# Regrouping the rows that form a tile, with the matching row numbering of the batch and dense fallbacks

A Trainium2 kernel in raw Bass, reviewed for correctness before it was run.

## The reference

~~~python
import numpy as np
import jax
import jax.numpy as jnp
def _softmax(x, axis=-1):
    return jax.nn.softmax(x, axis=axis)
def _gelu(x):
    return jax.nn.gelu(x, approximate=True)
def _silu(x):
    return jax.nn.silu(x)
def _sigmoid(x):
    return jax.nn.sigmoid(x)
def _layernorm(x, axis=-1, eps=1e-5):
    m = jnp.mean(x, axis=axis, keepdims=True)
    v = jnp.var(x, axis=axis, keepdims=True)
    return (x - m) / jnp.sqrt(v + eps)
def _scatter_add(tgt, idx, src, axis=0):
    return tgt.at[idx].add(src)
def _segment_sum(src, seg, n):
    return jax.ops.segment_sum(src, seg, n)
kernel_name = 'mk_adj_preln_d1_adj_512_4799a3'
def setup_inputs(seed: int = 0):
    np.random.seed(seed)
    _w = jnp.asarray
    def _rec_inputs():
        import jax
        import jax.numpy as jnp
        _gk = jax.random.key(seed)
        x = -0.0002928 + 1 * jax.random.normal(jax.random.fold_in(_gk, 1), (8192, 512), jnp.float32)
        _a = jax.random.bernoulli(jax.random.fold_in(_gk, 2), 0.000488281, (8192, 8192))
        _a = jnp.logical_or(_a, jnp.swapaxes(_a, -1, -2))
        _a = jnp.logical_or(_a, jnp.eye(8192, dtype=bool))
        _af = _a.astype(jnp.float32)
        _af = _af * jax.random.uniform(jax.random.fold_in(_gk, 3), (8192, 8192), jnp.float32, 0.05, 5.41998)
        adj = _af
        return x, adj
    x, adj = _rec_inputs()
    def _L0_gnn_setup():
        import jax, jax.numpy as jnp
        import numpy as np
        N = 8192
        D = 512
        EPS = 1e-12
        key = jax.random.key(seed)
        k1, k2 = jax.random.split(key)
        cur = jax.random.normal(k1, (N, D), dtype=jnp.float32)
        incidence_m = jax.random.normal(k2, (N, N), dtype=jnp.float32)
        return {'cur': cur, 'incidence_m': incidence_m}
    _L0_gnn_all = _L0_gnn_setup()
    _L0_gnn_in = {k: v for k, v in _L0_gnn_all.items() if k in ()}
    del _L0_gnn_all
    return {
        "x": x,
        "adj": adj,
    }
def reference(x, adj):
    import jax
    import jax.numpy as jnp
    def _L0_gnn_ref(cur, incidence_m):
        import jax, jax.numpy as jnp
        import numpy as np
        N = 8192
        D = 512
        EPS = 1e-12
        mask = incidence_m > 0
        head = jax.lax.stop_gradient(mask.astype(incidence_m.dtype))
        head = head / jnp.maximum(jnp.sqrt(jnp.sum(head * head, axis=-1, keepdims=True)), EPS)
        inc = incidence_m + head
        edge_fea = inc @ cur
        edge_degree = jnp.sum(inc, axis=-1, keepdims=True)
        return edge_fea / edge_degree
    h = jnp.maximum(_layernorm(x, axis=-1), 0.0)
    x = x + _L0_gnn_ref(h, adj)
    return x
_drawn_inputs = setup_inputs
def setup_inputs(seed=0):
    import zlib
    import numpy as np
    out = dict(_drawn_inputs(seed))
    spreads = {}
    factors = {}
    for name, (base, spread) in spreads.items():
        noise = np.random.default_rng([zlib.crc32(name.encode()), seed]).standard_normal(out[name].shape)
        drawn = base * np.exp(spread * noise) if base else spread * noise
        out[name] = jnp.asarray(drawn.astype(out[name].dtype))
    for name, factor in factors.items():
        out[name] = (out[name] * factor).astype(out[name].dtype)
    return out
~~~

## The kernel before

This version passed the check below.

Parts that the change does not touch are left out, as marked.

~~~python
import concourse.bass as bass
from concourse import mybir
from contextlib import ExitStack
P = 128
def add_graph_layer(nc, x, adj, out):
    fp32 = mybir.dt.float32
    bf16 = mybir.dt.bfloat16
    u32 = mybir.dt.uint32
    ALU = mybir.AluOpType
    ACT = mybir.ActivationFunctionType
    AX = mybir.AxisListType
    N, D = x.shape
    TILES = N // P
    EPS_NORM = 1e-5
    HALF = N // 2
    CHUNKS = 4
    CW = HALF // CHUNKS
    UP = 2.0 ** 100
    DOWN = 2.0 ** -100
    SPLIT = 2.0 ** 50
    LEAST = 2.0 ** -24
    MOST = 2.0 ** 24
    ZERO = 2.0 ** -100
    CAND = 8 * CHUNKS
    OWN = 2 * CHUNKS
    SPILL = CAND - OWN
    EXTRA = 4
    PLACES = EXTRA * P
    SKIP = 16384.0
    PAY = 3 * SPILL
    PARTS = N // CW
    B_CAND = 8 * PARTS
    B_SPILL = B_CAND - OWN
    B_PAY = 3 * B_SPILL
    ROWS = 4
    LN = N // (P * ROWS)
    BATCH = TILES
    KB = N // P
    HCH = 8
    NCH = KB // HCH
    x_ln = x.rearrange("(c p j) d -> c p j d", p=P, j=ROWS)
    x_t = x.rearrange("(t p) d -> t p d", p=P)
    out_t = out.rearrange("(t p) d -> t p d", p=P)
    adj_t = adj.rearrange("(t p) n -> t p n", p=P)
    adj_h = adj.rearrange("(t p) (h c) -> t p h c", p=P, h=2)
    ctx = ExitStack()
    with ctx:
        def sb(name, shape, dt):
            return ctx.enter_context(nc.sbuf_tensor(name, shape, dt))
        def sem(name):
            return ctx.enter_context(nc.semaphore(name))
        h = nc.dram_tensor("h_scratch", [N, D], fp32, kind="Internal").ap()
        h_ln = h.rearrange("(c p j) d -> c p j d", p=P, j=ROWS)
        h_blk = h.rearrange("(c k p) d -> c p k d", p=P, k=HCH)
        A = sb("adj_tile", [P, 2, N], fp32)
        F = sb("folded", [P, CHUNKS, CW], fp32)
        G = sb("gathered_rows", [P, 2 * (OWN + EXTRA), D], fp32)
        diag = sb("diag", [P, 2, OWN, P], fp32)
        W = sb("spill_matrix", [P, 2, EXTRA, P], fp32)
        junk = sb("junk", [P, 2, 2 * CW], bf16)
        xres = sb("x_residual", [P, 2, D], fp32)
        osb = sb("out_tile", [P, 2, D], fp32)
        ident = sb("ident", [P, P], fp32)
        ones = sb("ones", [P, 1], fp32)
        tri = sb("lanes_before", [P, P], fp32)
        differ = sb("half_difference", [P, P], bf16)
        last_half = sb("last_lane_half", [P, 1], fp32)
        zero_unit = sb("zero_unit", [P, 1], fp32)
        count_eps = sb("count_eps", [P, 1], fp32)
        placeno = sb("place_number", [P, PLACES], fp32)
        place1 = sb("place_plus_half", [P, EXTRA], fp32)
        placed = sb("place_plus_one", [P, EXTRA], fp32)
        base_own = sb("slot_base", [P, 2, OWN], fp32)
        base_spill = sb("minus_spill_base", [P, SPILL], fp32)
        b_base_spill = sb("minus_batch_base", [P, B_SPILL], fp32)
        row_left = sb("skip_minus_row", [P, TILES], fp32)
        tile1 = sb("tile_plus_one", [P, TILES], fp32)
        cv = sb("cand_word", [P, 2, B_CAND], fp32)
        ci = sb("cand_index", [P, 2, B_CAND], u32)
        ge = sb("right_half", [P, B_CAND], fp32)
        low = sb("left_word", [P, B_CAND], fp32)
        val = sb("cand_value", [P, B_CAND], fp32)
        pos_all = sb("cand_sign", [P, 2, B_CAND], fp32)
        active = sb("row_active", [P, 1], fp32)
        cola = sb("column_if_any", [P, B_CAND], fp32)
        colb = sb("column_less_base", [P, B_CAND], fp32)
        idx = sb("slot_column", [P, 2, OWN], u32)
        rank = sb("spill_rank", [P, 2, B_SPILL], fp32)
        root = sb("root", [P, 2], fp32)
        head = sb("head", [P, 1], fp32)
        inc = sb("inc", [P, B_CAND], fp32)
        rdeg = sb("inv_degree", [P, 1], fp32)
        wpay = sb("weights_and_payload", [P, 2, OWN + B_PAY], fp32)
        minus_off = sb("half_minus_offset", [P, 2], fp32)
        reach = sb("from_first_place", [P, PLACES], bf16)
        owner = sb("owner", [P, PLACES], fp32)
        hit = sb("own_entry", [P, EXTRA, SPILL], fp32)
        b_hit = sb("batch_entry", [P, 2, B_SPILL], fp32)
        b_taken = sb("batch_taken", [P, 2, 2, B_SPILL], fp32)
        taken = sb("taken", [P, EXTRA, 2, SPILL], fp32)
        entry = sb("entry", [P, 2, EXTRA, 2], fp32)
        spidx = sb("spill_column", [P, 2, EXTRA], u32)
        q_all = sb("zero_units", [P, TILES + 1, 4], fp32)
        right_all = sb("right_counts", [P, TILES + 1], fp32)
        cnt_all = sb("counts", [P, TILES + 1], fp32)
        deg_all = sb("degrees", [P, TILES + 1], fp32)
        end_all = sb("spill_end", [P, TILES + 1], fp32)
        z_left = sb("zeros_left", [P, TILES], fp32)
        z_right = sb("zeros_right", [P, TILES], fp32)
        well = sb("tests_passed", [P, TILES], fp32)
        bad = sb("bad_rows", [P, TILES], fp32)
        bad_cnt = sb("bad_in_lane", [P, 1], fp32)
        bad_rank = sb("bad_rank", [P, TILES], fp32)
        bad_pay = sb("bad_payload", [P, 3, TILES], fp32)
        bad_hit = sb("bad_hit", [P, TILES], fp32)
        bad_taken = sb("bad_taken", [P, 2, TILES], fp32)
        bad_entry = sb("bad_entry", [P, 2], fp32)
        bad_row = sb("bad_row_number", [P, 1], u32)
        b_well = sb("batch_tests", [P, 8], fp32)
        b_mark = sb("batch_marks", [P, TILES], fp32)
        badk = sb("bad_key", [1, TILES], fp32)
        badl = sb("bad_list", [1, TILES], fp32)
        badu = sb("bad_list_int", [1, TILES], u32)
        badn = sb("bad_number", [1, 1], fp32)
        badnu = sb("bad_number_int", [1, 1], u32)
        st = sb("ln_stats", [P, 2, ROWS, 6], fp32)
        mv = sb("ln_mean_var", [P, 2, ROWS, 2], fp32)
        ve = sb("ln_var_eps", [P, 2, ROWS], fp32)
        sd = sb("ln_std", [P, 2, ROWS], fp32)
        rs = sb("ln_rstd", [P, 2, ROWS], fp32)
        nb = sb("ln_bias", [P, 2, ROWS], fp32)
        incT = sb("inc_T", [P, 2, P], fp32)
        dcnt = sb("dense_count", [P, 1], fp32)
        drt = sb("dense_root", [P, 1], fp32)
        dhd = sb("dense_head", [P, 1], fp32)
        ddeg = sb("dense_degree", [P, 1], fp32)
        drd = sb("dense_inv_degree", [P, 1], fp32)
        def xin(b):
            return G[:, ROWS * b:ROWS * (b + 1), :]
        def hst(b):
            return G[:, ROWS * (4 + b):ROWS * (5 + b), :]
        def slot(b, s):
            return G[:, (OWN + EXTRA) * b + s, :]
        def chunk(b, j):
            return A[:, b, 2 * CW * j:2 * CW * (j + 1)].rearrange("p (h c) -> p h c", h=2)
        def cands(t):
            return B_CAND if t == BATCH else CAND
        def by_rank(ap, t):
            return ap[:, 0:cands(t)].rearrange("p (s e) -> p e s", e=8)
        def ranked(ap, t):
            return ap[:, 0:cands(t)].rearrange("p (e s) -> p e s", e=8)
        def spilled(ap, t):
            return ap[:, OWN:cands(t)]
        def pos(t):
            return pos_all[:, t % 2]
        def less(t):
            b = 1 if t == BATCH else t % 2
            return minus_off[:, b:b + 1]
        def paid(t, k):
            n = cands(t) - OWN
            return wpay[:, t % 2, OWN + k * n:OWN + (k + 1) * n]
        def spill_total(t):
            return rank[:, t % 2, cands(t) - OWN - 1:cands(t) - OWN]
        acc = [ctx.enter_context(nc.psum_tensor(f"acc{b}", [P, D], fp32)) for b in range(3)]
        poff = ctx.enter_context(nc.psum_tensor("poff", [P, 512], fp32))
        powner = ctx.enter_context(nc.psum_tensor("powner", [P, PLACES], fp32))
        pbrought = ctx.enter_context(nc.psum_tensor("pbrought", [P, 512], fp32))
        pturned = ctx.enter_context(nc.psum_tensor("pturned", [P, PLACES], fp32))
        ptr = [ctx.enter_context(nc.psum_tensor("ptr", [P, 512], fp32)), pturned]
        pdense = powner
        const_step = sem("const_step")
        passed = sem("passed")
        consts_set = sem("consts_set")
        ln_loaded = [sem(f"ln_loaded{b}") for b in range(4)]
        ln_stat = sem("ln_stat")
        ln_aggr = sem("ln_aggr")
        ln_var = sem("ln_var")
        ln_root = sem("ln_root")
        ln_rstd = sem("ln_rstd")
        ln_scaled = sem("ln_scaled")
        ln_done = sem("ln_done")
        h_stored = [sem(f"h_stored{b}") for b in range(2)]
        adj_loaded = [[sem(f"adj_loaded{b}{j}") for j in range(CHUNKS)] for b in range(2)]
        x_loaded = [sem(f"x_loaded{b}") for b in range(2)]
        checked = sem("checked")
        folded = sem("folded")
        vals_found = sem("vals_found")
        idx_found = sem("idx_found")
        halves_told = sem("halves_told")
        low_ready = sem("low_ready")
        val_ready = sem("val_ready")
        signs_ready = sem("signs_ready")
        ranks_ready = sem("ranks_ready")
        cola_ready = sem("cola_ready")
        colb_ready = sem("colb_ready")
        idx_ready = sem("idx_ready")
        col_paid = sem("col_paid")
        root_ready = sem("root_ready")
        head_ready = sem("head_ready")
        inc_ready = sem("inc_ready")
        rdeg_ready = sem("rdeg_ready")
        weights_ready = sem("weights_ready")
        places_paid = sem("places_paid")
        offset_ready = sem("offset_ready")
        minus_ready = sem("minus_ready")
        end_ready = sem("end_ready")
        reach_ready = sem("reach_ready")
        owner_found = sem("owner_found")
        owner_ready = sem("owner_ready")
        brought = sem("brought")
        turned = sem("turned")
        hit_ready = sem("hit_ready")
        taken_ready = sem("taken_ready")
        entry_ready = sem("entry_ready")
        spidx_ready = sem("spidx_ready")
        w_ready = sem("w_ready")
        diag_ready = sem("diag_ready")
        own_gathered = [[sem(f"own_gathered{b}{g}") for g in range(2)] for b in range(2)]
        spill_gathered = [sem(f"spill_gathered{b}") for b in range(2)]
        own_done = sem("own_done")
        acc_ready = sem("acc_ready")
        out_ready = sem("out_ready")
        out_stored = [sem(f"out_stored{b}") for b in range(2)]
        halves_set = sem("halves_set")
        bad_step = sem("bad_step")
        bad_counted = sem("bad_counted")
        bad_offset = sem("bad_offset")
        bad_paid = sem("bad_paid")
        bad_brought = sem("bad_brought")
        bad_entered = sem("bad_entered")
        bad_listed = sem("bad_listed")
        batch_adj = sem("batch_adj")
        batch_x = sem("batch_x")
        batch_stored = sem("batch_stored")
        bad_marked = sem("bad_marked")
        bad_summed = sem("bad_summed")
        list_step = sem("list_step")
        list_ready = sem("list_ready")
        d_adj = sem("d_adj")
        d_x = sem("d_x")
        d_h = [sem(f"d_h{b}") for b in range(2)]
        d_step = sem("d_step")
        d_count = sem("d_count")
        d_root = sem("d_root")
        d_inc = sem("d_inc")
        d_tr = sem("d_tr")
        d_copied = sem("d_copied")
        d_mm = sem("d_mm")
        d_out = sem("d_out")
        d_stored = sem("d_stored")
        def turn(t):
            return t // 2 + 1
        block = ctx.enter_context(nc.Block())
        @block.sync
        def _(sp):
            def ln_load(c):
                if c >= 4:
                    sp.wait_ge(ln_done, c - 3)
                sp.dma_start(xin(c % 4), x_ln[c]).then_inc(ln_loaded[c % 4], 16)
            def ln_store(c):
                sp.wait_ge(ln_done, c + 1)
                sp.dma_start(h_ln[c], hst(c % 2)).then_inc(h_stored[c % 2], 16)
            def load_chunk(t, j):
                if t >= 2:
                    sp.wait_ge(folded, CHUNKS * (t - 2) + j + 1)
                    sp.wait_ge(checked, 4 * (t - 2) + 2 * (j // 2) + 2)
                sp.dma_start(chunk(t % 2, j), adj_h[t, :, :, CW * j:CW * (j + 1)]).then_inc(adj_loaded[t % 2][j], 16)
            def load_x(t):
                if t >= 2:
                    sp.wait_ge(own_done, t - 1)
                sp.dma_start(xres[:, t % 2], x_t[t]).then_inc(x_loaded[t % 2], 16)
            def store_tile(t):
                sp.wait_ge(out_ready, t + 1)
                sp.dma_start(out_t[t], osb[:, t % 2]).then_inc(out_stored[t % 2], 16)
            for c in range(4):
                ln_load(c)
            for c in range(4, LN):
                ln_store(c - 4)
                ln_load(c)
            load_chunk(0, 0)
            for c in range(LN - 4, LN):
                ln_store(c)
                if c < LN - 1:
                    load_chunk(0, c - (LN - 4) + 1)
            for j in range(CHUNKS):
                load_chunk(1, j)
            load_x(0)
            load_x(1)
            for t in range(TILES):
                if t + 2 < TILES:
                    load_chunk(t + 2, 0)
                    load_chunk(t + 2, 1)
                if t >= 4:
                    store_tile(t - 4)
                if t >= 2:
                    load_x(t)
                if t + 2 < TILES:
                    load_chunk(t + 2, 2)
                    load_chunk(t + 2, 3)
            for t in range(TILES - 4, TILES):
                store_tile(t)
            for b in range(2):
                sp.wait_ge(out_stored[b], 16 * (TILES // 2))
            sp.wait_ge(list_ready, 1)
            n = sp.value_load(badnu[0:1, 0:1], min_val=0, max_val=TILES)
            with sp.If(n > 0):
                with sp.Fori(0, n) as j:
                    t = sp.value_load(badu[0:1, bass.ds(j, 1)], min_val=0, max_val=TILES - 1)
                    sp.wait_ge(batch_stored, 16)
                    sp.dma_start(A[:, 0, :], adj_t[t]).then_inc(d_adj, 16)
                    sp.dma_start(xres[:, 0], x_t[t]).then_inc(d_x, 16)
                    for c in range(NCH):
                        if c >= 2:
                            sp.wait_ge(d_mm, j * KB + (c - 1) * HCH)
                        sp.dma_start(G[:, HCH * (c % 2):HCH * (c % 2 + 1), :], h_blk[c]).then_inc(d_h[c % 2], 16)
                    sp.wait_ge(d_out, j + 1)
                    sp.dma_start(out_t[t], osb[:, 0]).then_inc(d_stored, 16)
                    sp.wait_ge(d_stored, j * 16 + 16)
                    sp.sem_inc(passed, 1)
        @block.gpsimd
        def _(pool):
            steps = [0]
            def step(ins):
                steps[0] += 1
                ins.then_inc(const_step, 1)
                pool.wait_ge(const_step, steps[0])
            def count_up(view, pattern, base, lane):
                step(nc.gpsimd.iota(view, pattern=pattern, base=base, channel_multiplier=lane,
                                    allow_small_or_imprecise_dtypes=True))
            def on_diagonal(view, base, fill):
                step(nc.gpsimd.affine_select(out=view, in_=view, compare_op=ALU.not_equal, fill=fill, base=base,
                                             pattern=[[-1, P]], channel_multiplier=1))
            step(nc.gpsimd.memset(ident[:], 0.0))
            on_diagonal(ident[:], 0, 1.0)
            step(nc.gpsimd.memset(ones[:], 1.0))
            step(nc.gpsimd.memset(zero_unit[:], ZERO))
            step(nc.gpsimd.memset(count_eps[:], 1e-24))
            step(nc.gpsimd.memset(differ[:], 0.0))
            on_diagonal(differ[:], 0, 0.5)
            on_diagonal(differ[:], -1, -0.5)
            step(nc.gpsimd.memset(last_half[:], 0.0))
            step(nc.gpsimd.affine_select(out=last_half[:], in_=last_half[:], compare_op=ALU.not_equal, fill=0.5,
                                         base=1 - P, pattern=[[0, 1]], channel_multiplier=1))
            step(nc.gpsimd.memset(tri[:], 1.0))
            step(nc.gpsimd.affine_select(out=tri[:], in_=tri[:], compare_op=ALU.is_gt, fill=0.0,
                                         base=0, pattern=[[1, P]], channel_multiplier=-1))
            count_up(placeno[:], [[1, PLACES]], 0, 0)
            count_up(placed[:], [[P, EXTRA]], 1, 1)
            count_up(base_own[:, 0], [[0, 2], [CW, CHUNKS]], int(SKIP), 0)
            count_up(base_own[:, 1], [[CW, PARTS]], int(SKIP), 0)
            count_up(base_spill[:], [[0, 6], [-CW, CHUNKS]], 0, 0)
            count_up(b_base_spill[:], [[0, 7], [-CW, PARTS]], 0, 0)
            count_up(row_left[:], [[-P, TILES]], int(SKIP), -1)
            count_up(tile1[:], [[1, TILES]], 1, 0)
            pool.sem_inc(consts_set, 1)
            def gather(into, column, done):
                nc.gpsimd.indirect_dma_start(
                    out=into, out_offset=None, in_=h[:, :],
                    in_offset=bass.IndirectOffsetOnAxis(ap=column, axis=0),
                    bounds_check=N - 1, oob_is_err=False).then_inc(done, 16)
            def gather_own(t):
                b = t % 2
                pool.wait_ge(idx_ready, t + 1)
                if t >= 2:
                    pool.wait_ge(own_done, t - 1)
                for s in range(OWN):
                    gather(slot(b, s), idx[:, b, s:s + 1], own_gathered[b][s // CHUNKS])
            def gather_spill(t):
                b = t % 2
                pool.wait_ge(spidx_ready, t + 1)
                if t >= 2:
                    pool.wait_ge(acc_ready, t - 1)
                for g in range(EXTRA):
                    gather(slot(b, OWN + g), spidx[:, b, g:g + 1], spill_gathered[b])
            for b in range(2):
                pool.wait_ge(h_stored[b], 16 * (LN // 2))
            gather_own(0)
            gather_own(1)
            for t in range(2, TILES):
                gather_spill(t - 2)
                gather_own(t)
            gather_spill(TILES - 2)
            gather_spill(TILES - 1)
            pool.wait_ge(bad_listed, 1)
            pool.wait_ge(folded, CHUNKS * TILES)
            pool.wait_ge(checked, 4 * TILES)
            nc.gpsimd.indirect_dma_start(
                out=A[:, 0, :], out_offset=None, in_=adj[:, :],
                in_offset=bass.IndirectOffsetOnAxis(ap=bad_row[:, 0:1], axis=0),
                bounds_check=N - 1, oob_is_err=False).then_inc(batch_adj, 16)
            pool.wait_ge(own_done, TILES - 1)
            nc.gpsimd.indirect_dma_start(
                out=xres[:, 0], out_offset=None, in_=x[:, :],
                in_offset=bass.IndirectOffsetOnAxis(ap=bad_row[:, 0:1], axis=0),
                bounds_check=N - 1, oob_is_err=False).then_inc(batch_x, 16)
            gather_own(BATCH)
            gather_spill(BATCH)
            for b in range(2):
                pool.wait_ge(out_stored[b], 16 * (TILES // 2))
            pool.wait_ge(out_ready, BATCH + 1)
            nc.gpsimd.indirect_dma_start(
                out=out[:, :], out_offset=bass.IndirectOffsetOnAxis(ap=bad_row[:, 0:1], axis=0),
                in_=osb[:, 0], in_offset=None,
                bounds_check=N - 1, oob_is_err=False).then_inc(batch_stored, 16)
            pool.wait_ge(batch_stored, 16)
        @block.scalar
        def _(act):
            def ln_sqrt(c):
                act.wait_ge(ln_var, c + 1)
                nc.scalar.activation(sd[:, c % 2], ve[:, c % 2], ACT.Sqrt).then_inc(ln_root, 1)
            def ln_apply(c):
                act.wait_ge(ln_scaled, c + 1)
                if c >= 2:
                    act.wait_ge(h_stored[c % 2], 16 * (c // 2))
                for j in range(ROWS):
                    last = nc.scalar.activation(hst(c % 2)[:, j], xin(c % 4)[:, j], ACT.Relu,
                                                bias=nb[:, c % 2, j:j + 1], scale=rs[:, c % 2, j:j + 1])
                last.then_inc(ln_done, 1)
            def check(t, k):
                pair, half = k // 2, k % 2
                n = 4 * t + k
                if n >= 2:
                    act.wait_ge(checked, n - 1)
                for j in (2 * pair, 2 * pair + 1):
                    act.wait_ge(adj_loaded[t % 2][j], 16 * turn(t))
                both = A[:, t % 2, 4 * CW * pair:4 * CW * (pair + 1)].rearrange("p (j h c) -> p j h c", j=2, h=2)
                nc.scalar.activation(junk[:, n % 2].rearrange("p (j c) -> p j c", j=2), both[:, :, half], ACT.Relu,
                                     bias=zero_unit[:], scale=-UP,
                                     accum_out=q_all[:, t, k:k + 1]).then_inc(checked, 1)
            def check_batch(k):
                n = 4 * BATCH + k
                act.wait_ge(checked, n - 1)
                act.wait_ge(batch_adj, 16)
                nc.scalar.activation(junk[:, n % 2], A[:, 0, 2 * CW * k:2 * CW * (k + 1)], ACT.Relu,
                                     bias=zero_unit[:], scale=-UP,
                                     accum_out=q_all[:, BATCH, k:k + 1]).then_inc(checked, 1)
            def roots(t):
                act.wait_ge(signs_ready, t + 1)
                if t >= 2:
                    act.wait_ge(head_ready, t - 1)
                nc.scalar.activation(root[:, t % 2:t % 2 + 1], cnt_all[:, t:t + 1], ACT.Sqrt,
                                     bias=count_eps[:]).then_inc(root_ready, 1)
            def reach_places(t):
                act.wait_ge(offset_ready, t + 1)
                if t >= 2:
                    act.wait_ge(reach_ready, t - 1)
                    act.wait_ge(places_paid, t - 1)
                nc.scalar.activation(less(t), poff[:, 0:1], ACT.Copy, bias=0.5, scale=-1.0).then_inc(minus_ready, 1)
                nc.scalar.activation(end_all[:, t:t + 1], poff[:, 0:1], ACT.Identity,
                                     bias=spill_total(t)).then_inc(end_ready, 1)
                act.wait_ge(minus_ready, t + 1)
                if t >= 1:
                    act.wait_ge(owner_found, t)
                nc.scalar.activation(reach[:], placeno[:], ACT.Sign, bias=less(t)).then_inc(reach_ready, 1)
            def copy_owner(t):
                act.wait_ge(owner_found, t + 1)
                if t >= 1:
                    act.wait_ge(turned, t)
                nc.scalar.activation(owner[:], powner[:], ACT.Identity, bias=last_half[:]).then_inc(owner_ready, 1)
            def spill_columns(t):
                act.wait_ge(entry_ready, t + 1)
                if t >= 2:
                    act.wait_ge(spill_gathered[t % 2], 16 * EXTRA * (t // 2))
                nc.scalar.activation(spidx[:, t % 2], entry[:, t % 2, :, 1], ACT.Copy, bias=SKIP,
                                     scale=-1.0).then_inc(spidx_ready, 1)
            def spill_matrix(t):
                act.wait_ge(turned, t + 1)
                if t >= 2:
                    act.wait_ge(acc_ready, t - 1)
                for g in range(EXTRA):
                    last = nc.scalar.activation(W[:, t % 2, g], pturned[:, g * P:(g + 1) * P], ACT.Copy,
                                                scale=entry[:, t % 2, g, 0:1])
                last.then_inc(w_ready, 1)
            def own_matrices(t):
                act.wait_ge(weights_ready, t + 1)
                if t >= 2:
                    act.wait_ge(own_done, t - 1)
                for s in range(OWN):
                    last = nc.scalar.activation(diag[:, t % 2, s], ident[:], ACT.Copy, scale=wpay[:, t % 2, s:s + 1])
                last.then_inc(diag_ready, 1)
            def finish_tile(t):
                act.wait_ge(acc_ready, t + 1)
                if t >= 2:
                    act.wait_ge(out_stored[t % 2], 16 * (t // 2))
                nc.scalar.activation(osb[:, t % 2], acc[t % 3][:], ACT.Copy).then_inc(out_ready, 1)
            def period(t):
                p, q, r, f = t - 1, t - 2, t - 3, t - 4
                scan = t < TILES
                if scan:
                    check(t, 0)
                if q >= 0:
                    own_matrices(q)
                if f >= 0:
                    finish_tile(f)
                if p >= 0:
                    roots(p)
                if q >= 0:
                    copy_owner(q)
                if r >= 0:
                    spill_columns(r)
                    spill_matrix(r)
                if scan:
                    check(t, 1)
                    check(t, 2)
                if p >= 0:
                    reach_places(p)
                if scan:
                    check(t, 3)
            act.wait_ge(consts_set, 1)
            nc.scalar.activation(place1[:], placed[:], ACT.Copy, bias=-0.5).then_inc(halves_set, 1)
            for c in range(LN):
                ln_sqrt(c)
                ln_apply(c)
            for t in range(TILES + 1):
                period(t)
            copy_owner(TILES - 1)
            act.wait_ge(bad_offset, 1)
            act.wait_ge(places_paid, TILES - 1)
            act.wait_ge(reach_ready, TILES - 1)
# ... lines 520 to 530 left out
            act.wait_ge(bad_entered, 1)
            nc.scalar.activation(bad_row[:], bad_entry[:, 0:1], ACT.Copy, bias=SKIP, scale=-1.0).then_inc(bad_listed, 1)
            own_matrices(TILES - 1)
            finish_tile(TILES - 3)
# ... lines 535 to 555 left out
            act.wait_ge(list_ready, 1)
            n = act.value_load(badnu[0:1, 0:1], min_val=0, max_val=TILES)
            with act.If(n > 0):
                with act.Fori(0, n) as j:
# ... lines 560 to 562 left out
        def _(dve):
            def ln_chunk(c):
# ... lines 565 to 567 left out
                dve.wait_ge(ln_loaded[c % 4], 16 * (c // 4 + 1))
                for j in range(ROWS):
                    nc.vector.bn_stats(st[:, p, j], xin(c % 4)[:, j]).then_inc(ln_stat, 1)
                for j in range(ROWS):
                    dve.wait_ge(ln_stat, ROWS * c + j + 1)
                    nc.vector.bn_aggr(mv[:, p, j], st[:, p, j]).then_inc(ln_aggr, 1)
                dve.wait_ge(ln_aggr, ROWS * c + ROWS)
                nc.vector.tensor_scalar(ve[:, p], mv[:, p, :, 1], EPS_NORM, None, ALU.add).then_inc(ln_var, 1)
                dve.wait_ge(ln_root, c + 1)
# ... lines 577 to 580 left out
            def fold(t, j):
                dve.wait_ge(adj_loaded[t % 2][j], 16 * turn(t))
                if t >= 1:
                    dve.wait_ge(idx_found, CHUNKS * (t - 1) + j + 1)
                a = chunk(t % 2, j)
                nc.vector.scalar_tensor_tensor(out=F[:, j], in0=a[:, 1], scalar=UP, in1=a[:, 0],
                                               op0=ALU.mult, op1=ALU.add).then_inc(folded, 1)
# ... lines 588 to 594 left out
            def batch_columns(j):
                return A[:, 0, CW * j:CW * (j + 1)]
            def batch_values(j):
                dve.wait_ge(batch_adj, 16)
# ... lines 599 to 631 left out
            def columns(t):
                dve.wait_ge(cola_ready, t + 1)
                dve.wait_ge(signs_ready, t + 1)
                nc.vector.scalar_tensor_tensor(out=colb[:, 0:cands(t)], in0=pos(t)[:, 0:cands(t)], scalar=-SKIP,
                                               in1=cola[:, 0:cands(t)],
                                               op0=ALU.mult, op1=ALU.add).then_inc(colb_ready, 1)
# ... lines 638 to 687 left out
            def period(t):
# ... lines 689 to 742 left out
                if small:
                    weights(p)
            for c in range(LN):
                ln_chunk(c)
            dve.wait_ge(consts_set, 1)
# ... lines 748 to 776 left out
            step(nc.vector.tensor_tensor_scan(bad_rank[:], bad[:], bad[:], 0.0, ALU.add, ALU.bypass))
            step(nc.vector.tensor_copy(bad_pay[:, 0], row_left[:]))
            step(nc.vector.tensor_copy(bad_pay[:, 1], tile1[:]))
            pay_places(TILES - 1)
            find_entry(TILES - 2)
# ... lines 782 to 850 left out
            step(nc.vector.scalar_tensor_tensor(out=b_well[:, 7:8], in0=b_well[:, 6:7], scalar=4.5, in1=active[:],
                                                op0=ALU.is_lt, op1=ALU.mult))
            step(nc.vector.tensor_scalar(b_mark[:], tile1[:], bad_entry[:, 1:2], b_well[:, 7:8], ALU.is_equal,
                                         ALU.mult))
            step(nc.vector.scalar_tensor_tensor(out=b_mark[:], in0=bad_pay[:, 2], scalar=float(P), in1=b_mark[:],
# ... lines 856 to 865 left out
            list_of(nc.vector.tensor_copy(badnu[:], badn[:]))
            list_of(nc.vector.tensor_tensor(badk[:], badk[:], tile1[0:1, :], ALU.mult))
            for r in range(TILES // 8):
                e = slice(8 * r, 8 * r + 8)
                list_of(nc.vector.max(out=badl[:, e], in_=badk[:]))
                list_of(nc.vector.match_replace(out=badk[:], in_to_replace=badl[:, e], in_values=badk[:],
                                                imm_value=0.0))
            nc.vector.tensor_scalar(badu[:], badl[:], -1.0, 0.0, ALU.add, ALU.max).then_inc(list_ready, 1)
            dve.wait_ge(list_ready, 1)
            n = dve.value_load(badnu[0:1, 0:1], min_val=0, max_val=TILES)
            D_STEPS = 2
            with dve.If(n > 0):
                with dve.Fori(0, n) as j:
                    dve.wait_ge(d_adj, j * 16 + 16)
                    nc.vector.tensor_scalar(A[:, 1, :], A[:, 0, :], 0.0, 0.0, ALU.is_gt, ALU.add,
                                            accum_out=dcnt[:]).then_inc(d_count, 1)
# ... lines 882 to 894 left out
                    dve.wait_ge(d_step, j * D_STEPS + D_STEPS)
                    dve.wait_ge(d_x, j * 16 + 16)
                    nc.vector.scalar_tensor_tensor(out=osb[:, 0], in0=pdense[:], scalar=drd[:], in1=xres[:, 0],
                                                   op0=ALU.mult, op1=ALU.add).then_inc(d_out, 1)
        @block.tensor
        def _(pe):
# ... lines 901 to 934 left out
            def residual(t):
# ... lines 936 to 939 left out
                else:
                    pe.wait_ge(x_loaded[t % 2], 16 * turn(t))
                nc.tensor.matmul(acc[t % 3][:], ident[:], xres[:, t % 2], start=True, stop=False)
            def product_own(t, g):
                pe.wait_ge(diag_ready, t + 1)
# ... lines 945 to 1012 left out
            pe.wait_ge(list_ready, 1)
            n = pe.value_load(badnu[0:1, 0:1], min_val=0, max_val=TILES)
            with pe.If(n > 0):
                with pe.Fori(0, n) as j:
# ... lines 1017 to 1030 left out
_INS = ['x', 'adj']
_OUTS = [((8192, 512), 'float32')]
def kernel(**inputs):
# ... lines 1034 to 1039 left out
    for name in _INS:
        a = _np.ascontiguousarray(inputs[name])
        arrays[f"in_{name}_dram"] = a
        args.append(nc.dram_tensor(f"in_{name}_dram", a.shape, _mybir.dt.from_np(a.dtype), kind="ExternalInput").ap())
    for i, (shape, dtype) in enumerate(_OUTS):
        dt = _mybir.dt.from_np(_np.dtype(dtype))
        args.append(nc.dram_tensor(f"out_{i}_dram", shape, dt, kind="ExternalOutput").ap())
# ... lines 1047 to 1051 left out
~~~

## The change

Each tile of 128 rows is redefined so that lane p of tile t = 4c + j holds row 512c + 4p + j, the row order the layer-norm stage already uses for its chunks. The loads of `x` and `adj` and the stores of `out` follow through new rearranged views. The repair pass gets its row numbers from a new `row_left` pattern. The dense fallback now lists the first row of each bad tile instead of a tile number, and addresses its 128 rows with a runtime start and a step of `ROWS`.

~~~diff
--- before.py
+++ after.py
@@ -38,12 +38,12 @@
     KB = N // P
     HCH = 8
     NCH = KB // HCH
     x_ln = x.rearrange("(c p j) d -> c p j d", p=P, j=ROWS)
-    x_t = x.rearrange("(t p) d -> t p d", p=P)
-    out_t = out.rearrange("(t p) d -> t p d", p=P)
-    adj_t = adj.rearrange("(t p) n -> t p n", p=P)
-    adj_h = adj.rearrange("(t p) (h c) -> t p h c", p=P, h=2)
+    x_t = x.rearrange("(c p j) d -> c j p d", p=P, j=ROWS)
+    out_t = out.rearrange("(c p j) d -> c j p d", p=P, j=ROWS)
+    adj_h = adj.rearrange("(c p j) (h n) -> c j p h n", p=P, j=ROWS, h=2)
+    FIRST_ROW = P * ROWS * (LN - 1) + ROWS - 1
     ctx = ExitStack()
     with ctx:
         def sb(name, shape, dt):
             return ctx.enter_context(nc.sbuf_tensor(name, shape, dt))
@@ -73,9 +73,9 @@
         base_own = sb("slot_base", [P, 2, OWN], fp32)
         base_spill = sb("minus_spill_base", [P, SPILL], fp32)
         b_base_spill = sb("minus_batch_base", [P, B_SPILL], fp32)
         row_left = sb("skip_minus_row", [P, TILES], fp32)
-        tile1 = sb("tile_plus_one", [P, TILES], fp32)
+        tile1 = sb("first_row_plus_one", [P, TILES], fp32)
         cv = sb("cand_word", [P, 2, B_CAND], fp32)
         ci = sb("cand_index", [P, 2, B_CAND], u32)
         ge = sb("right_half", [P, B_CAND], fp32)
         low = sb("left_word", [P, B_CAND], fp32)
@@ -263,16 +263,16 @@
             def load_chunk(t, j):
                 if t >= 2:
                     sp.wait_ge(folded, CHUNKS * (t - 2) + j + 1)
                     sp.wait_ge(checked, 4 * (t - 2) + 2 * (j // 2) + 2)
-                sp.dma_start(chunk(t % 2, j), adj_h[t, :, :, CW * j:CW * (j + 1)]).then_inc(adj_loaded[t % 2][j], 16)
+                sp.dma_start(chunk(t % 2, j), adj_h[t // ROWS, t % ROWS, :, :, CW * j:CW * (j + 1)]).then_inc(adj_loaded[t % 2][j], 16)
             def load_x(t):
                 if t >= 2:
                     sp.wait_ge(own_done, t - 1)
-                sp.dma_start(xres[:, t % 2], x_t[t]).then_inc(x_loaded[t % 2], 16)
+                sp.dma_start(xres[:, t % 2], x_t[t // ROWS, t % ROWS]).then_inc(x_loaded[t % 2], 16)
             def store_tile(t):
                 sp.wait_ge(out_ready, t + 1)
-                sp.dma_start(out_t[t], osb[:, t % 2]).then_inc(out_stored[t % 2], 16)
+                sp.dma_start(out_t[t // ROWS, t % ROWS], osb[:, t % 2]).then_inc(out_stored[t % 2], 16)
             for c in range(4):
                 ln_load(c)
             for c in range(4, LN):
                 ln_store(c - 4)
@@ -304,18 +304,18 @@
             sp.wait_ge(list_ready, 1)
             n = sp.value_load(badnu[0:1, 0:1], min_val=0, max_val=TILES)
             with sp.If(n > 0):
                 with sp.Fori(0, n) as j:
-                    t = sp.value_load(badu[0:1, bass.ds(j, 1)], min_val=0, max_val=TILES - 1)
+                    row = sp.value_load(badu[0:1, bass.ds(j, 1)], min_val=0, max_val=FIRST_ROW)
                     sp.wait_ge(batch_stored, 16)
-                    sp.dma_start(A[:, 0, :], adj_t[t]).then_inc(d_adj, 16)
-                    sp.dma_start(xres[:, 0], x_t[t]).then_inc(d_x, 16)
+                    sp.dma_start(A[:, 0, :], adj[bass.ds(row, P, step=ROWS), :]).then_inc(d_adj, 16)
+                    sp.dma_start(xres[:, 0], x[bass.ds(row, P, step=ROWS), :]).then_inc(d_x, 16)
                     for c in range(NCH):
                         if c >= 2:
                             sp.wait_ge(d_mm, j * KB + (c - 1) * HCH)
                         sp.dma_start(G[:, HCH * (c % 2):HCH * (c % 2 + 1), :], h_blk[c]).then_inc(d_h[c % 2], 16)
                     sp.wait_ge(d_out, j + 1)
-                    sp.dma_start(out_t[t], osb[:, 0]).then_inc(d_stored, 16)
+                    sp.dma_start(out[bass.ds(row, P, step=ROWS), :], osb[:, 0]).then_inc(d_stored, 16)
                     sp.wait_ge(d_stored, j * 16 + 16)
                     sp.sem_inc(passed, 1)
         @block.gpsimd
         def _(pool):
@@ -349,10 +349,10 @@
             count_up(base_own[:, 0], [[0, 2], [CW, CHUNKS]], int(SKIP), 0)
             count_up(base_own[:, 1], [[CW, PARTS]], int(SKIP), 0)
             count_up(base_spill[:], [[0, 6], [-CW, CHUNKS]], 0, 0)
             count_up(b_base_spill[:], [[0, 7], [-CW, PARTS]], 0, 0)
-            count_up(row_left[:], [[-P, TILES]], int(SKIP), -1)
-            count_up(tile1[:], [[1, TILES]], 1, 0)
+            count_up(row_left[:], [[-P * ROWS, LN], [-1, ROWS]], int(SKIP), -ROWS)
+            count_up(tile1[:], [[P * ROWS, LN], [1, ROWS]], 1, 0)
             pool.sem_inc(consts_set, 1)
             def gather(into, column, done):
                 nc.gpsimd.indirect_dma_start(
                     out=into, out_offset=None, in_=h[:, :],
~~~

## The check

The check is the build for the chip, then a run in the instruction-level simulator with its race detector on. The run must end, and the outputs must be finite and agree with the reference within bounds. The ways it can end:

A. it passes
B. a data race: two accesses to the same memory (SBUF, PSUM or DRAM) that nothing orders, a PSUM bank conflict among them
C. a semaphore race: a wait that different increments can meet, or an increment or clear that is not ordered with a wait and can change what the wait sees
D. deadlock or hang: instructions wait on each other for ever, whether the build finds the cycle, the simulator stops, or the run times out
E. NaN or inf turns up in an output or on the way
F. wrong values: finite, but they differ from the reference by more than the check allows
G. a read of memory that was never written or still holds another tile's data, or an access out of bounds
H. the build refuses the kernel: no space, an operand or instruction that the hardware rules do not allow, or a check of the builder such as low-precision accumulation
I. the chip stops the program with an error

## The review, before the run

**Row mapping.** `x_t`, `adj_h` and `out_t` all use `(c p j)` with `p=P, j=ROWS`, and all are indexed `[t // ROWS, t % ROWS]`. Input, residual and output therefore name the same row 512c + 4p + j. LN is 16, so t runs to 4·15 + 3 = 63 and every row is covered once. `h_ln` and `h_blk` are unchanged, so `h` stays in natural order and the column gathers still find their rows.

**Shapes.** `adj_h[...]` leaves [128, 2, 1024] after two integer indices, which matches `chunk`. Its partition step is 32768 elements. The Trainium skill's SBUF page reports a 16-bit step overflow at that value, but for engine operands. `h_blk` already gives a DMA a DRAM step of 65536 elements, so the size has a precedent in the version that passed.

**Row numbers for the batch.** `row_left` uses pattern `[[-P * ROWS, LN], [-1, ROWS]]`, base 16384 and lane step -4. At flat position 4c + j this gives 16384 − (512c + j + 4p), and `bad_row` subtracts it from `SKIP` again. A two-level pattern over a flat view already exists in `base_own[:, 0]`. An unused place still yields 16384, beyond `bounds_check=N - 1`, and is skipped.

**Tile keys.** `tile1` becomes 512c + j + 1: distinct, never zero, at most 7684.
- It travels in `bad_pay[:, 1]` beside `row_left`, whose values reach 16384, so fp32 exactness is no worse than before.
- The `is_equal` test against `bad_entry[:, 1:2]` compares the same integers.
- The `max` and `match_replace` rounds need positive keys and get them. Subtracting one gives the first row, including row 0.

**Dense addressing.** The largest start is `FIRST_ROW` = 512·15 + 3 = 7683. The last row touched is 7683 + 127·4 = 8191, exactly inside `N`. In elements of `adj`, 7683·8192 + 127·32768 + 8191 = 67108863, the last element. The three `bass.ds(row, P, step=ROWS)` accesses agree with one another and with the tile mapping. `A[:, 0, :]` and `xres[:, 0]` keep their shapes, so the visible dense arithmetic does not depend on the numbering.

**Least trusted place.** These dynamic strided slices must build even if `n` is zero. A builder that bounds a slice by start + size·step would see 7683 + 512 = 8195 and refuse it. A check on the last element accepts it. The code shows no earlier use of `step=` with `bass.ds`, so this stays a residual build risk.

**DRAM ordering.** Consecutive output stores now interleave by row. `store_tile(t)` and `store_tile(t+1)` may be in flight together, but their bytes are disjoint. Only a detector comparing bounding ranges would object. The indirect batch store still waits for both `out_stored` counts. Each dense store waits for those and for `batch_stored`, and `d_stored` orders the trips.

**Semaphores and SBUF reuse.** No wait or increment changes. `adj_loaded` still gets 16 per chunk and `x_loaded` 16 per tile, against `16 * turn(t)`. `folded` and `checked` still guard reuse of `A`; `own_done` guards `xres`; `out_stored` guards `osb`. The transfers still have 128 partitions outermost.

**PSUM.** No matmul, bank or evacuation changes.

**Capacity.** A row has about 9 nonzeros. Some 353 entries spill per tile against 512 places, with a deviation near 24. Collisions between halves give a few dozen bad rows against 128 batch places. A 512-row span lies within one 1024-column chunk, so the diagonal still falls in one chunk per tile and the statistics do not move.

**Uninitialised reads.** `row_left` and `tile1` are still filled in full (16·4 = 64 values) before `consts_set`.

Chances: A 84%, B 3%, C 1%, D 1%, E 1%, F 3%, G 1%, H 5%, I 1%.

Forecast: A.

## The result

The version passed the check. It also gave the right result on a Trainium2 chip.

## Which parts matter

Each of these was run through the same check:

- the change without its part at lines 267 to 267 (from `sp.dma_start(chunk(t % 2, j), adj_h[t, :, :, CW * j:CW * (j + 1)]).the`) of the kernel before: was refused by the build ("IndexError: slice (Some(0), Some(1024), None) for dimension 3 is out of range [0, 2] for [16, 4, 128, 2, 4096] /   line 1047, in kernel: add_graph_layer(nc, *args) /   line 254, in add_graph_layer: @block.sync")
- the change without its part at lines 271 to 274 (from `sp.dma_start(xres[:, t % 2], x_t[t]).then_inc(x_loaded[t % 2], 16)`) of the kernel before: was refused by the build ("AssertionError: in_.size() = 262144, out.size() = 65536 in_.shape = (4, 128, 512), out.shape = (128, 512) /   line 1047, in kernel: add_graph_layer(nc, *args) /   line 254, in add_graph_layer: @block.sync")

## Why

**One row map on every static path.** Lane p of tile t = 4c + j now holds row 512c + 4p + j. `x_t`, `out_t` and `adj_h` share the `(c p j)` split, and `load_x`, `load_chunk` and `store_tile` all index `[t // ROWS, t % ROWS]`. The adjacency row, the residual and the output row in a lane therefore belong together. `h_ln` and `h_blk` are unchanged, so `h` stays in natural row order and column numbers still select its rows.

Two runs show that these parts must move together. With the old `load_chunk` index, the build reported a slice out of range `[0, 2] for [16, 4, 128, 2, 4096]`: four subscripts on the five-dimensional view put the column slice on the half axis. With the old `x_t[t]` and `out_t[t]`, it reported, at the load, `in_.shape = (4, 128, 512), out.shape = (128, 512)`. Both slips stop at the build because the view gained an axis.

**The batch's row numbers.** Here nothing about shape protects the change. The line `[[-P * ROWS, LN], [-1, ROWS]]` with lane step `-ROWS` gives 16384 − (512c + j + 4p), which matches the views. The batch reads `adj` and `x` and writes `out` through the same `bad_row`. With the old pattern it would, for nearly every lane, recompute some other row correctly and leave the bad row as it was. That would build, and only values could show it (not run).

**The dense fallback's key.** `tile1` is now 512c + j + 1, from 1 to 7684. The values are distinct, and they are positive, as the `max` and `match_replace` rounds need. Where the lines are visible, the key lives in fp32 tiles: `tile1`, `bad_pay`, `bad_entry`, `badk` and `badl`. The Trainium skill's VectorE page gives fp32 internal compute, exact for integers below 2^24. A bf16 tile on that path would have held the old keys up to 64 exactly but not all of these (not run). The match `tile1[:], bad_entry[:, 1:2]` uses the same numbers on both sides.

After `-1.0` is added, `badu` holds the tile's first row, at most `FIRST_ROW` = 512·15 + 3 = 7683. The last row reached by `bass.ds(row, P, step=ROWS)` is 7683 + 4·127 = 8191, the last row of `adj`. The build accepted these slices. Had `tile1` kept tile numbers, tile 4 would have started at row 4 instead of row 512, on any trip that ran (not run).

**Ordering.** No wait or increment changed. Consecutive stores now interleave: tile 0 writes rows 0, 4, … 508 and tile 1 writes rows 1, 5, … 509. Their bytes are disjoint, and the race detector raised nothing. The batch store still waits for `16 * (TILES // 2)` on both `out_stored` semaphores. A dense trip waits for `batch_stored`, and `d_stored` closes the trip.

**What is not settled.** No run shows whether any tile reached the dense loop, or how many rows the batch repaired. If `n` was zero, the dense addressing was built but never executed, and only the arithmetic supports it. Some lines on the key's path are left out above, so exactness there is inferred from the tile types; the passing result supports it only if a batch row failed its tests, which no run shows.

## On a chip

The version gave the right result on a Trainium2 chip, so the interleaved loads and stores are settled for that run; nothing shown says whether the dense loop ran there. Speed also stays open: the lane pitch in `adj` rises from 32 KiB to 128 KiB, and the Trainium skill's DMA page reports lower rates at large power-of-two row pitches, with 512 KiB the smallest it lists.

## The review in hindsight

The forecast was right. The deciding step was to write the map 512c + 4p + j once and hold each consumer to it: the three views, `row_left`, `tile1` and the runtime slices. The end-of-range count, "7683 + 127·4 = 8191, exactly inside `N`", closed the out-of-bounds suspicion.

The least trusted place, whether a builder would bound the strided slice at 8195, was a fair doubt, because no visible line had used `step=` with `bass.ds`. The passing build closed it. The worry about a detector that compares bounding ranges was also raised in the right place and did not materialise.

Two things are missing. The review says that the dense slices must build even if `n` is zero, but not that the check would then give no evidence about the dense values. It also checks the `row_left` formula without noting how quietly a wrong one would behave: the batch uses `bad_row` for its reads and its write alike, so a stale pattern would leave bad rows unrepaired without any error from the build.

## What to carry to other kernels

When a change redefines which rows form a tile, list every place that encodes the map and work out in each a row number for a tile and lane where the old and new maps differ: views, index tables, keys and runtime slices. A new axis in a view can make stale static indexing fail at the build, as two runs here showed, but tables of numbers and, as in `adj[bass.ds(row, P, step=ROWS), :]`, runtime starts that stay in range have no such guard. For a runtime slice with a step, compute the last element touched from the largest start.
